# A change to a kernel

A Trainium2 kernel in Tile. Each change is traced through the code before it is run; then its result is given, and at the end why.

## The inputs

From the reference program:

~~~python
kernel_name = 'mk_adaln_ffn_d2_seqx_r4_0cfc04'
~~~

The reference program's inputs, by name, type and shape:

~~~text
x: float32 [128, 64, 512]
cond_2048: float32 [128, 512]
L0_cond_W_ih: float32 [512, 1536]
L0_cond_W_hh: float32 [512, 1536]
L0_cond_b_ih: float32 [1536]
L0_cond_b_hh: float32 [1536]
L0_ffn_weight: float32 [512, 512]
L0_ffn_bias: float32 [512]
L1_cond_b: float32 [512]
L1_ffn_gate_w: float32 [64, 512]
L1_ffn_w_gate: float32 [64, 512, 352]
L1_ffn_w_up: float32 [64, 512, 352]
L1_ffn_w_down: float32 [64, 352, 512]
L1_ffn_sw_gate: float32 [512, 704]
L1_ffn_sw_up: float32 [512, 704]
L1_ffn_sw_down: float32 [704, 512]
~~~

## The kernel

This version passes the check below. Parts that the changes do not touch are left out, as marked.

~~~python
from contextlib import ExitStack, nullcontext
import concourse.bass as bass
import concourse.tile as tile
from concourse import mybir
from concourse.masks import make_identity
from concourse._compat import with_exitstack
F32 = mybir.dt.float32
BF16 = mybir.dt.bfloat16
I32 = mybir.dt.int32
U8 = mybir.dt.uint8
F32R = mybir.dt.float32r
AF = mybir.ActivationFunctionType
ALU = mybir.AluOpType
AX = mybir.AxisListType
PSUM = bass.MemoryType.PSUM
DRAM = bass.MemoryType.DRAM
P = 128
B = 128
T = 64
D = 512
KD = D // P
NE = 64
TOPK = 6
CAP = 64
EI = 352
SI = 704
NT = B * T
NPAD = 64
TW = D + NE
DS = 16
NSL = D // 2 // DS
EPS = 1e-10
def expert_chunks():
    return [(c * P, min(P, EI - c * P)) for c in range((EI + P - 1) // P)]
# ... lines 35 to 57 left out
):
    nc = tc.nc
    dram = ctx.enter_context(tc.tile_pool(name="dram", bufs=1, space=DRAM))
    x1c = dram.tile([2 * NSL, T, B, DS], F32, name="x1c")
    tab = dram.tile([NT + NPAD, TW], F32, name="tab")
    tzd = dram.tile([2 * NSL, 2, T, DS, T // 2], F32, name="tzd")
    xts = dram.tile([T // 2, P, D], F32, name="xts")
    const = ctx.enter_context(tc.tile_pool(name="const", bufs=1))
    ident = const.tile([P, P], F32, name="ident")
    make_identity(nc, ident)
    before = const.tile([P, P], BF16, name="before")
# ... lines 69 to 78 left out
    ci = const.tile([P, 1], I32, name="ci")
    nc.gpsimd.iota(ci, pattern=[[0, 1]], base=0, channel_multiplier=1)
    c2i = const.tile([P, CAP], I32, name="c2i")
    nc.gpsimd.iota(c2i, pattern=[[2, CAP]], base=0, channel_multiplier=0)
    def load_rows(dst, src):
        return nc.sync.dma_start(out=dst, in_=src.rearrange("(k p) n -> p k n", p=P))
    conv = ExitStack()
    tzs, xcs = [], []
    cb = conv.enter_context(
        tc.tile_pool(name="cb", bufs=1, side="right", reuse_waits="tile")
    ).tile([P, D], F32, name="cb")
    def conv_buffers(i):
        cv = conv.enter_context(
            tc.tile_pool(name=f"cv{i}", bufs=1, side="right", reuse_waits="tile")
        )
        tz = cv.tile([P, 2, 2, DS, T // 2], F32, name=f"tz{i}")
        tzs.append(tz)
        xcs.append(cv.tile([P, B, DS], F32, name=f"xc{i}"))
    def clear(i):
        nc.gpsimd.memset(tzs[i], 0.0)
    NCB = 4
# ... lines 100 to 102 left out
    out_t = out[0:NT, :].rearrange("(b t) d -> t b d", t=T)
    HALVES = [(0, T // 2), (1, 0)]
    def toeplitz(q):
# ... lines 106 to 117 left out
        )
    def load_toeplitz(sl):
        for hf in range(2):
            for u, s0 in HALVES:
                (nc.sync if sl < NCB else nc.gpsimd).dma_start(
                    out=tzs[sl % NCB][2 * s0 + hf :: 2, hf, u], in_=tzd[2 * sl + hf, u, s0:]
                )
    def load_steps(sl, steps):
        for hf in range(2):
            nc.sync.dma_start(
                out=xcs[sl % NCB][2 * steps.start + hf : 2 * steps.stop : 2],
                in_=x1c[2 * sl + hf, steps],
            )
    TAIL = 2
    def load_piece(sl):
        load_toeplitz(sl)
        load_steps(sl, slice(0, T))
    LAST = 16
    grouped = []
    def conv_group(sl, g, ps):
        ps = ps.rearrange("p (j h t) -> p j h t", j=4, h=2)
        for j in range(4):
# ... lines 140 to 150 left out
    HK = KD // 2
    HD = D // 2
    gis_ = ExitStack()
    ps_gi = gis_.enter_context(tc.tile_pool(name="ps_gi", bufs=1, space=PSUM))
    with (
        tc.tile_pool(name="io0", bufs=3) as io0,
        tc.tile_pool(name="xp", bufs=2) as xpp,
        tc.tile_pool(name="gi", bufs=9) as gip,
        tc.tile_pool(name="gt", bufs=2) as gtp,
        tc.tile_pool(name="el0", bufs=2) as el0,
        tc.tile_pool(name="w0", bufs=1) as w0,
        tc.tile_pool(name="ps_gh", bufs=1, space=PSUM) as ps_gh,
        tc.tile_pool(name="ps_f", bufs=1, space=PSUM) as ps_f,
    ):
        xps, xns = {}, {}
        def load_pair(t, queue=nc.gpsimd):
            xp = xpp.tile([P, 2, KD, B], F32, name="xp")
            queue.dma_start(out=xp, in_=xT[t : t + 2].rearrange("t p k b -> p t k b"))
            xps[t] = xp
        def load_x(t):
            xn = io0.tile([P, D], F32, name="xn")
            (nc.sync if t < 3 else nc.gpsimd).dma_start(out=xn, in_=x[:, t, :])
            xns[t] = xn
        xps[0] = xpp.tile([P, 2, KD, B], F32, name="xp")
        h = el0.tile([P, D], F32, name="h")
        whh = [w0.tile([P, KD, D], F32, name=f"whh{c}") for c in range(3)]
        sgn = w0.tile([P, KD, D], F32R, name="sgn")
        bhn = w0.tile([P, D], F32, name="bhn")
        fb = w0.tile([P, D], F32, name="fb")
        scale = w0.tile([P, 1], F32, name="scale")
        zrow = w0.tile([NPAD, TW], F32, name="zrow")
        ones = w0.tile([P, P], F32, name="ones")
        part = w0.tile([P, T], F32, name="part")
        total = w0.tile([P, 1], F32, name="total")
        half = w0.tile([P, 1], F32, name="half")
        nhalf = w0.tile([P, 1], F32, name="nhalf")
        wi_ = ExitStack()
        wi = wi_.enter_context(tc.tile_pool(name="wi", bufs=1))
        bi = wi.tile([P, 3 * D], F32, name="bi")
        wih = [
            [wi.tile([P, HK, D], F32, name=f"wih{c}{k}") for k in range(2)] if c else
            [[wi.tile([P, HK, HD], F32, name=f"wih0{k}{n}") for n in range(2)] for k in range(2)]
            for c in range(3)
        ]
        def block(c, k, n):
            return wih[c][k][:, :, n * HD : (n + 1) * HD] if c else wih[c][k][n]
        xc0 = xcs[0].rearrange("p b e -> p (b e)")
        cols = [slice(c * D, (c + 1) * D) for c in range(3)]
        def repeated(dst, row):
            nc.sync.dma_start(out=dst, in_=row.partition_broadcast(P))
        def load_block(k, n):
            load_rows(wih[0][k][n], w_ih[k * HD : (k + 1) * HD, n * HD : (n + 1) * HD])
        def load_half(c, k):
            load_rows(wih[c][k], w_ih[k * HD : (k + 1) * HD, cols[c]])
# ... lines 205 to 217 left out
        for c in (0, 2, 1):
            repeated(bi[:, cols[c]], b_ih[cols[c]])
            if c != 2:
                bh[c] = el0.tile([P, D], F32, name="r")
# ... lines 222 to 236 left out
        ps = ps_f.tile([P, D], F32, name="psf")
# ... lines 238 to 240 left out
        def prepare(c):
            w11, w12, w21, w22 = (block(c, k, n) for k in range(2) for n in range(2))
            t1, t2, t4 = (wi.tile([P, HK, HD], F32, name=f"t{n}{c}") for n in (1, 2, 4))
            in_order(nc.vector.tensor_sub, t1, w12, w11)
            in_order(nc.vector.tensor_sub, t2, w22, t1)
            in_order(nc.vector.tensor_sub, w12, w22, w12)
            in_order(nc.vector.tensor_sub, t4, w21, t2)
            wsum[c] = {1: w11, 2: w21, 3: w22, 4: t4, 5: t1, 6: t2, 7: w12}
        summed, chain = [], []
        def in_order(op, *operands):
            with tc.issue_after(summed[-1].ins) if summed else nullcontext():
                summed.append(op(*operands))
        def first_biases(t):
            for c in (0, 2, 1):
                b = bi[:, cols[c]]
                if t == 0 and c in bh:
                    in_order(nc.vector.tensor_add, b, b, bh[c])
                in_order(nc.vector.tensor_add, gis[t, c], gis[t, c], b)
        def first_products(c, xp):
            for t in range(2):
                gis[t, c] = gip.tile([P, 2, HD], F32, name="gi").rearrange("p h d -> p (h d)")
            accs = {}
            for k in range(2):
                for n in range(2):
                    for t in range(2):
                        if k == 0:
                            accs[t, n] = ps_gi.tile(
# ... lines 268 to 284 left out
        def pair_operands(t):
            xp = xps.pop(t)
            x11, x12 = xp[:, 0, :HK], xp[:, 0, HK:]
            x21, x22 = xp[:, 1, :HK], xp[:, 1, HK:]
            s = xpp.tile([P, 3, HK, B], F32, name="xs")
            s1, s2, s4 = s[:, 0], s[:, 1], s[:, 2]
            engine = nc.gpsimd
            engine.tensor_add(s1, x21, x22)
            engine.tensor_sub(s2, s1, x11)
            engine.tensor_sub(x21, x11, x21)
            engine.tensor_sub(s4, x12, s2)
            return {1: x11, 2: x12, 3: s4, 4: x22, 5: s1, 6: s2, 7: x21}
        class Chunk:
            def __init__(self, t, c, ops):
                self.c, self.ops, self.ws = c, ops, wsum[c]
                self.g = [gip.tile([P, 2, HD], F32, name="gi") for _ in range(2)]
                gis[t, c], gis[t + 1, c] = (g.rearrange("p h d -> p (h d)") for g in self.g)
                self.ps = {}
            def product(self, n):
# ... lines 304 to 312 left out
                if first:
                    self.ps[name] = ps_gi.tile([P, D], F32, name=name)[:, :HD]
# ... lines 315 to 327 left out
                both = ps.unsqueeze(1).to_broadcast([P, 2, HD])
                b = bi[:, cols[self.c]].rearrange("p (h d) -> p h d", h=2)
                if n == 1:
                    self.p1 = gtp.tile([P, 2, HD], F32, name="p1")
                    add(self.p1, both, b)
                elif n == 6:
                    self.u2 = gtp.tile([P, 2, HD], F32, name="u2")
                    add(self.u2, both, self.p1)
                elif n == 7:
                    self.u3 = gtp.tile([P, HD], F32, name="u3")
# ... lines 338 to 346 left out
        def input_gates():
            prev = None
            xp = xps.pop(0)
            for c in (0, 2, 1):
# ... lines 351 to 358 left out
            for t in range(2, T, 2):
                ops = pair_operands(t)
                for c in (0, 2, 1):
                    cur = Chunk(t, c, ops)
                    for n in (1, 6, 7, 3, 2, 4, 5):
                        which = prev if n == 3 else cur
                        if which:
                            which.product(n)
                            yield
                    prev = cur
            prev.product(3)
            yield
        def turned_up(src):
            ps = ps_f.tile([P, D], F32, name="psf").rearrange("p (k b) -> p k b", k=KD)
            for k in range(KD):
                nc.tensor.transpose(ps[:, k, :], src[:, k * P : (k + 1) * P], ident)
            return ps
        def transposed(src):
            ps = turned_up(src)
            hT = el0.tile([P, KD, B], F32, name="hT")
            nc.scalar.copy(hT, ps)
            return hT
        def parts(hT):
            hi = el0.tile([P, KD, B], F32R, name="hhi")
            nc.scalar.copy(hi, hT)
            lo = el0.tile([P, KD, B], F32R, name="hlo")
            nc.vector.tensor_sub(lo, hT, hi)
            return hi, lo
        def ffn(t, pieces, i=None):
            xn = xns.pop(t)
            if t < 3:
                with tc.issue_after(i.ins):
                    nc.vector.tensor_add(xn, xn, fb)
            else:
                nc.gpsimd.tensor_add(xn, xn, fb)
            ps = ps_f.tile([P, D], F32, name="psf")
            for i, piece in enumerate(pieces):
                for k in range(KD):
                    nc.tensor.matmul(
                        ps,
                        piece[:, k, :],
                        sgn[:, k, :],
                        start=(i == 0 and k == 0),
                        stop=(i == 1 and k == KD - 1),
                    )
            if t < T - TAIL:
                x1 = io0.tile([P, D], F32, name="x1")
# ... lines 406 to 408 left out
            if t < T - TAIL:
                nc.sync.dma_start(
                    out=x1c[:, T - 1 - t, :, :].rearrange("q b e -> b q e"),
                    in_=x1.rearrange("b (q e) -> b q e", e=DS),
                )
            if t == T - 1 - TAIL:
                for sl in range(2):
                    load_steps(sl, slice(0, LAST))
                for sl in range(2, NCB):
                    load_piece(sl)
            (nc.gpsimd if t >= T - TAIL else nc.sync).dma_start(out=out_t[t], in_=x1)
            if t == T - 1 - LAST:
                for sl in range(2):
                    load_toeplitz(sl)
                    load_steps(sl, slice(LAST, T))
        stream = input_gates()
        load_x(0)
# ... lines 426 to 430 left out
        def ternary():
            for k in range(KD):
                with tc.issue_after(chain[-1].ins):
                    nc.vector.tensor_reduce(
                        part[:, k * T // KD : (k + 1) * T // KD],
# ... lines 436 to 442 left out
            ps_s = ps_f.tile([P, D], F32, name="psf")
            nc.tensor.matmul(ps_s[:, 0:1], ones, total, start=True, stop=True)
            nc.vector.tensor_scalar(scale, ps_s[:, 0:1], 1.0 / (D * D), None, ALU.mult)
            nc.vector.tensor_scalar(half, scale, EPS, 0.5, ALU.add, ALU.mult)
            nc.vector.tensor_scalar(nhalf, half, -1.0, None, ALU.mult)
            for k in range(KD):
                yield
                neg = el0.tile([P, D], F32, name="z")
                nc.vector.tensor_scalar(neg, wf[:, k, :], nhalf, None, ALU.is_lt)
                nc.vector.scalar_tensor_tensor(sgn[:, k, :], wf[:, k, :], half, neg, ALU.is_gt, ALU.subtract)
        for t in range(T):
            if t + 1 < T:
                load_x(t + 1)
            if t % 2 == 0 and 4 <= t + 4 < T:
                load_pair(t + 4)
            if t == 1:
                clear(0)
                clear(1)
            if 2 <= t < 2 * NSL + 2:
                toeplitz(t - 2)
            if t == T - TAIL:
# ... lines 464 to 467 left out
                tail = conv.enter_context(
                    tc.tile_pool(name="tail", bufs=1, side="right", reuse_waits="tile")
                )
                xl = tail.tile([P, TAIL, D], F32, name="xl")
                tap = tail.tile([P, TAIL, D], F32, name="tap")
                for j in range(TAIL):
                    nc.gpsimd.dma_start(out=tap[:, j], in_=cond[B - 1 - j].partition_broadcast(P))
                last += [xl, tap]
            ps_g = []
            for c in (0, 2, 1):
                ps = ps_gh.tile([P, D], F32, name=f"psgh{c}")
# ... lines 479 to 484 left out
            r = el0.tile([P, D], F32, name="r")
# ... lines 486 to 492 left out
            elif t == 1:
                for _ in range(3):
                    next(signs, None)
            n = el0.tile([P, D], F32, name="n")
            nc.vector.tensor_add(n, ps_n, bhn)
# ... lines 498 to 500 left out
            z = el0.tile([P, D], F32, name="z")
            nc.vector.tensor_add(z, ps_z, gis.pop((t, 1)))
            nc.scalar.activation(z, z, AF.Sigmoid)
            h_new = el0.tile([P, D], F32, name="h")
# ... lines 505 to 509 left out
            for j in range(11 - t % 2):
                next(stream, None)
                if t == 0 and j in (0, 4, 8):
                    next(signs)
            h = h_new
# ... lines 515 to 517 left out
        early = [
            conv_group(0, g, ps_gi.tile([P, D], F32, name=f"ps{n}")) for g, n in enumerate("xyw")
        ]
        with tc.issue_after(grouped[-1].ins):
            turned = turned_up(h)
        early.append(conv_group(0, 3, ps_gi.tile([P, D], F32, name="psz")))
        pieces = parts(turned)
        with tc.issue_after(grouped[-1].ins):
            ffn(T - 1, pieces)
    TH = T // 2
    cum = ctx.enter_context(tc.tile_pool(name="cum", bufs=1)).tile([P, T, NE], U8, name="cum")
    first = ExitStack()
    hids = []
    for h_ in (1, 0):
        hids.insert(
            0,
            first.enter_context(tc.tile_pool(name=f"hid{h_}", bufs=1)).tile(
                [P, TH, D], F32, name=f"hid{h_}"
            ),
        )
    def hid(t):
        return hids[t // TH][:, t % TH, :]
    xl, tap = last
    def tail_products():
        nc.vector.tensor_mul(tap[:, 1], tap[:, 1], xl[:, 0])
        nc.vector.tensor_tensor(
            xl, xl, tap[:, 0].unsqueeze(1).to_broadcast([P, TAIL, D]), ALU.mult
        )
        nc.vector.tensor_add(xl[:, 1], xl[:, 1], tap[:, 1])
    copy = conv.enter_context(tc.tile_pool(name="copy", bufs=1)).tile([P, 4, 2 * DS], F32, name="copy")
    def store_first(d, rows=None):
        for t in range(4):
            nc.gpsimd.dma_start(
                out=tab_t[t, :, d], in_=hid(t)[:, d] if rows is None else rows[:, t]
            )
    cb_h = cb.rearrange("p (q h d) -> p q h d", h=2, d=DS)
    with tc.tile_pool(name="ps_c", bufs=4, space=PSUM) as ps_c:
        for sl in range(NSL):
            if sl >= NCB:
                load_piece(sl)
            if sl == NSL - 1:
                store_first(slice(0, 2 * DS * (NSL - 2)))
                store_first(slice(2 * DS * (NSL - 2), 2 * DS * (NSL - 1)))
            for g in range(DS // 4):
                if early:
                    ps = early.pop(0)
                else:
                    ps = conv_group(sl, g, ps_c.tile([P, D], F32, name="psc"))
                d = slice(g * 4, g * 4 + 4)
                for th in range(2):
                    nc.vector.tensor_tensor(
                        hids[th][:, :, 2 * DS * sl : 2 * DS * (sl + 1)].rearrange(
                            "p t (h d) -> p t h d", h=2
                        )[:, :, :, d],
                        ps[:, :, :, th * TH : (th + 1) * TH].rearrange("p j h t -> p t h j"),
                        cb_h[:, sl, :, d].unsqueeze(1).to_broadcast([P, TH, 2, 4]),
                        ALU.add,
                    )
            if sl >= NCB:
                if sl == NCB:
                    tail_products()
                d = slice(0 if sl == NCB else 2 * DS * sl, 2 * DS * (sl + 1))
                nc.vector.tensor_add(
                    hids[1][:, TH - TAIL :, d], hids[1][:, TH - TAIL :, d], xl[:, :, d]
                )
            if sl == NSL - 1:
                nc.scalar.copy(copy, hids[0][:, :4, D - 2 * DS :])
                store_first(slice(D - 2 * DS, D), copy)
    conv.close()
    gis_.close()
    w1 = ctx.enter_context(tc.tile_pool(name="w1", bufs=1, side="right", reuse_waits="tile"))
    sh = ctx.enter_context(tc.tile_pool(name="sh", bufs=1, side="right"))
    shu = ctx.enter_context(tc.tile_pool(name="shu", bufs=2, side="right"))
    ps_gu = ctx.enter_context(tc.tile_pool(name="ps_gu", bufs=1, space=PSUM))
    ps_y = ctx.enter_context(tc.tile_pool(name="ps_y", bufs=2, space=PSUM))
    full = SI // P
    rest = SI - full * P
    swd = w1.tile([P, full, D], F32, name="swd")
    st4 = w1.tile([P, HK, full * P], F32, name="st4")
    st2 = w1.tile([P, HK, full * P], F32, name="st2")
    st1 = w1.tile([P, HK, full * P], F32, name="st1")
    gw = w1.tile([P, KD, NE], F32, name="gw")
    load_rows(gw, gateT)
    swr = w1.tile([P, KD, 2, rest], F32, name="swr")
    load_rows(swr[:, :, 0, :], sw_gate[:, full * P :])
    load_rows(swr[:, :, 1, :], sw_up[:, full * P :])
    swg = w1.tile([P, KD, full * P], F32, name="swg")
    load_rows(swg, sw_gate[:, : full * P])
    swu = w1.tile([P, KD, full * P], F32, name="swu")
    loaded = load_rows(swu, sw_up[:, : full * P])
    swdr = w1.tile([P, D], F32, name="swdr")
    sws = {1: swg[:, :HK], 2: swg[:, HK:], 3: swu[:, HK:], 4: st4, 5: st1, 6: st2, 7: swu[:, :HK]}
    def prepare_shared(c):
        w11, w12, w21, w22, t4, t1, t2 = (
            w[:, :, c * P : (c + 1) * P]
            for w in (sws[1], sws[7], sws[2], sws[3], st4, st1, st2)
        )
        nc.vector.tensor_sub(t1, w12, w11)
        nc.vector.tensor_sub(t2, w22, t1)
        nc.vector.tensor_sub(w12, w22, w12)
        return nc.vector.tensor_sub(t4, w21, t2)
    NB = 4
    marks = []
    products = []
    def behind(instructions, when=True):
        return tc.issue_after(instructions[-1].ins) if when and instructions else nullcontext()
    NI = T // NB
    QT = NB // 2 * P
    xrows = {}
    def rows_of(i):
        if i in xrows:
            return xrows[i]
        return hids[i * NB // TH][:, i * NB % TH : i * NB % TH + NB, :]
    def winograd(n, accs, lhs, rhs, k0=0):
        name = {1: "x", 2: "x", 6: "y", 7: "w", 4: "w", 5: "z", 3: "z"}[n]
        first = n in (1, 6, 7, 5)
        if first:
            accs[name] = (
                ps_y.tile([P, D], F32, name="y")
                if n == 6
                else ps_gu.tile([P, D], F32, name=f"ps{name}")
            )[:, :QT]
        ps = accs[name]
        for k in range(HK):
            r = rhs(k)
            i = nc.tensor.matmul(
                ps.rearrange("p (j b) -> p j b", b=P) if len(r.shape) == 3 else ps,
                lhs(k),
                r,
                start=(first and k == 0),
                stop=(k == HK - 1),
                skip_group_check=not first,
            )
        products.append(i)
        return ps
    add, mul = nc.vector.tensor_add, nc.vector.tensor_mul
    class Block:
        def __init__(self, c, ops, aT):
            self.c, self.ops, self.aT, self.accs = c, ops, aT[:, c], {}
        def product(self, n):
            ps = winograd(
                n,
                self.accs,
                lambda k: sws[n][:, k, self.c * P : (self.c + 1) * P],
                lambda k: self.ops[n][:, k],
            )
            one, two = self.aT[:, :QT], self.aT[:, QT:]
            if n == 1:
                self.u2 = shu.tile([P, QT], F32, name="u2")
                nc.scalar.copy(self.u2, ps)
            elif n == 6:
                add(self.u2, self.u2, ps)
            elif n == 7:
                self.u3 = sh.tile([P, QT], F32, name="u3")
                self.summed = add(self.u3, ps, self.u2)
            elif n == 5:
                add(two, ps, self.u3)
                mul(two, two, self.g2)
            elif n == 2:
                self.g1 = sh.tile([P, QT], F32, name="g1")
                nc.scalar.activation(self.g1, ps, AF.Silu)
            elif n == 4:
                self.g2 = sh.tile([P, QT], F32, name="g2")
# ... lines 681 to 685 left out
    PLAIN = 2
    sds, downs = {}, []
    def prepare_down():
        t = sh.tile([P, 3 * D], F32, name="space")
        t1, t2, t4 = (
            t[:, n * D : (n + 1) * D].rearrange("p (k d) -> p k d", k=HK) for n in range(3)
        )
        w11, w12 = swd[:, :HK, :HD], swd[:, :HK, HD:]
        w21, w22 = swd[:, HK : 2 * HK, :HD], swd[:, HK : 2 * HK, HD:]
        nc.vector.tensor_sub(t1, w12, w11)
        nc.vector.tensor_sub(t2, w22, t1)
        nc.vector.tensor_sub(w12, w22, w12)
        nc.vector.tensor_sub(t4, w21, t2)
        sds.update({1: w11, 2: w21, 3: w22, 4: t4, 5: t1, 6: t2, 7: w12})
    class Down:
        def __init__(self, p, aT, aTr, space):
            self.p, self.aT, self.aTr, self.accs = p, aT, aTr, {}
            self.steps = [slice(p * QT + j * P, p * QT + (j + 1) * P) for j in range(2)]
            s1, s2 = (
                space[:, (6 + n) * QT : (7 + n) * QT].rearrange("p (k b) -> p k b", k=HK)
                for n in range(2)
            )
            x11, x12 = (aT[:, h_ * HK : (h_ + 1) * HK, self.steps[0]] for h_ in range(2))
            x21, x22 = (aT[:, h_ * HK : (h_ + 1) * HK, self.steps[1]] for h_ in range(2))
            add(s1, x21, x22)
            nc.vector.tensor_sub(s2, s1, x11)
# ... lines 712 to 714 left out
        def last_sum(self):
            s4 = sh.tile([P, QT], F32, name="g1").rearrange("p (k b) -> p k b", k=HK)
            nc.vector.tensor_sub(s4, self.x12, self.ops[6])
            self.ops[3] = s4
        def product(self, n):
            ps = winograd(
                n, self.accs, lambda k: self.ops[n][:, k], lambda k: sds[n][:, k]
            )
            if n == 1:
                self.u2 = shu.tile([P, QT], F32, name="u2")
                nc.scalar.copy(self.u2, ps)
                add(self.u2, self.u2, self.accs["y"])
            elif n == 7:
                self.u3 = sh.tile([P, QT], F32, name="u3")
                add(self.u3, ps, self.u2)
            elif n == 5:
                self.v = sh.tile([P, QT], F32, name="g2")
                downs.append(add(self.v, ps, self.u3))
        def block(self, name):
            if name == "v":
                self.accs["v"] = ps_y.tile([P, D], F32, name="y")[:, :QT]
            j, half_ = self.places[name]
            nc.tensor.matmul(
                self.accs[name],
                self.aT[:, full - 1, self.steps[j]],
                swd[:, full - 1, half_ * HD : (half_ + 1) * HD],
                start=(name == "v"),
                stop=False,
                skip_group_check=name != "v",
            )
        places = {"x": (0, 0), "v": (1, 1), "z": (0, 1), "w": (1, 0)}
        def finish(self, rows, sums):
            for name in ("x", "v", "z", "w"):
                j, half_ = self.places[name]
                part = slice(j * rest, (j + 1) * rest)
                nc.tensor.matmul(
                    self.accs[name],
                    self.aTr[part, self.p],
                    swdr[part, half_ * HD : (half_ + 1) * HD],
                    start=False,
                    stop=True,
                    skip_group_check=name != "v",
                )
            for name, more in (("x", None), ("v", self.v), ("z", self.u2), ("w", self.u2)):
                j, half_ = self.places[name]
                cols = slice(half_ * HD, (half_ + 1) * HD)
                dst = rows[:, 2 * self.p + j, cols]
                if sums is not None:
                    old = sums[:, 2 * self.p + j, cols]
                    if more is not None:
                        add(old, old, more)
                    add(old, self.accs[name], old)
                elif more is None:
                    nc.scalar.copy(dst, self.accs[name])
                else:
                    add(dst, self.accs[name], more)
    def sums_space(i):
        if i < PLAIN:
            return sh.tile([P, 3 * D], F32, name="space")
        if i < NI // 2:
            return rows_of(i - 2).rearrange("p j d -> p (j d)")
        return esp.tile([P, 4 * D], F32, name="es")
    def shared(i, sums=None):
        rows = rows_of(i).rearrange("p j (k b) -> p k j b", k=KD)
        x11, x12 = rows[:, :HK, :2], rows[:, HK:, :2]
        x21, x22 = rows[:, :HK, 2:], rows[:, HK:, 2:]
        space = sums_space(i)
        s = space[:, : 3 * D].rearrange("p (n k j b) -> p n k j b", n=3, k=HK, j=2)
        s1, s2, s4 = s[:, 0], s[:, 1], s[:, 2]
        with behind(marks if i == 0 else downs):
            nc.vector.tensor_add(s1, x21, x22)
        marks.append(nc.vector.tensor_sub(s2, s1, x11))
        if i == PLAIN:
            prepare_down()
        gu = ps_y.tile([P, D], F32, name="y")
# ... lines 790 to 797 left out
        aT = sh.tile([P, full, NB * P], F32, name="aT")
        sg = aT[rest:, full - 1]
        nc.scalar.activation(sg, gu[:rest], AF.Silu)
        aTr = sh.tile([P, 2, P], F32, name="aTr")
        def rest_values():
            for j in range(2):
                part = slice(j * rest, (j + 1) * rest)
                a, b = (
                    v.rearrange("n (p j b) -> n p j b", p=2, j=2)[:, :, j] for v in (sg, gu[rest:])
                )
                mul(aTr[part], a, b)
# ... lines 809 to 811 left out
        yield
        prev = None
        for c in range(full):
            cur = Block(c, ops, aT)
            for n in (1, 6, 7, 3, 2, 4, 5):
                which = prev if n == 3 else cur
                if which:
                    with behind(products, i == 0 and c < 2):
                        which.product(n)
                    yield
                if n == 7 and c == 0:
                    with tc.issue_after(cur.summed.ins):
                        rest_values()
                if n == 7 and i == 0 and c + 1 < full:
                    prepare_shared(c + 1)
            prev = cur
        if i >= PLAIN:
            after = Down(0, aT, aTr, space)
        prev.product(3)
        yield
        if i < PLAIN:
            for p in range(2):
                ys = [
                    ps_y.tile([P, D], F32, name="y")
                    if p == 0
                    else ps_gu.tile([P, D], F32, name=f"ps{'wz'[j]}")
                    for j in range(2)
                ]
                for cs in (range(full - 1), range(full - 1, full)):
                    for j in range(2):
                        for c in cs:
# ... lines 843 to 850 left out
                for j in range(2):
                    part = slice(j * rest, (j + 1) * rest)
                    nc.tensor.matmul(ys[j], aTr[part, p], swdr[part], start=False, stop=True)
                for j in range(2):
                    nc.scalar.copy(hid(i * NB + 2 * p + j), ys[j])
        else:
            for p in range(2):
# ... lines 858 to 869 left out
                    after = Down(1, aT, aTr, space)
                yield
                down.product(3)
                for name in ("x", "w", "z"):
                    down.block(name)
                down.finish(rows_of(i), sums)
                if sums is not None:
                    for t in range(i * NB + 2 * p, i * NB + 2 * p + 2):
                        nc.sync.dma_start(out=out_t[t], in_=sums[:, t % NB])
                yield
    PIECES = 7 * full + 9
    def add_shared(i):
        for t in range(i * NB, i * NB + NB):
            nc.gpsimd.dma_start(out=out_t[t], in_=rows_of(i)[:, t % NB], accum_op=ALU.add)
    with (
        tc.tile_pool(name="sm", bufs=1) as sm,
        tc.tile_pool(name="ps_t1", bufs=2, space=PSUM) as ps_t1,
        tc.tile_pool(name="ps_l", bufs=1, space=PSUM) as ps_l,
    ):
        sc = sm.tile([P, NB, NE + 2], F32, name="sc")
        nc.gpsimd.memset(sc[:, :, NE:], -1.0)
        def turn(t):
            if t in (2, 3):
                ps = ps_y.tile([P, D], F32, name="y")
            else:
                ps = ps_t1.tile([P, D], F32, name="pst1")
            ps = ps.rearrange("p (k b) -> p k b", k=KD)
            for k in range(KD):
                last = nc.tensor.transpose(ps[:, k, :], hid(t)[:, k * P : (k + 1) * P], ident)
            return ps, last
        def route(its, turned={}):
            for i in its:
                for t in range(i * NB, i * NB + NB):
                    ps = turned[t] if t in turned else turn(t)[0]
                    with behind(marks, t in turned):
                        copied = nc.vector.tensor_copy(
                            hid(t).rearrange("p (k b) -> p k b", k=KD), ps
                        )
                    if t == NB - 1:
                        marks.append(copied)
                    if t >= TH:
                        nc.sync.dma_start(out=xts[t - TH], in_=hid(t))
                    yield
            lg = ps_l.tile([P, 2, 2, P], F32, name="lg")
            for n, i in enumerate(its):
                for k in range(KD):
                    for h_ in range(2):
                        nc.tensor.matmul(
                            lg[h_ * NE : (h_ + 1) * NE, n],
                            gw[:, k, :],
                            rows_of(i)[:, 2 * h_ : 2 * h_ + 2, k * P : (k + 1) * P],
                            start=(k == 0),
                            stop=(k == KD - 1),
                        )
            def logits(n):
                ls = sh.tile([P, QT], F32, name="g2").rearrange("p (j b) -> p j b", j=2)
                nc.scalar.copy(ls, lg[:, n])
                return ls
            ls = logits(0)
            yield
            for n, i in enumerate(its):
                if len(its) == 1:
                    lgT = ps_l.tile([P, 2, 2, P], F32, name="lg")[:, 0]
                else:
                    lgT = ps_t1.tile([P, D], F32, name="pst1")[:, :QT].rearrange(
# ... lines 935 to 939 left out
                nmax = sm.tile([P, NB], F32, name="nmax")
                nc.vector.tensor_reduce(nmax, lgT, AX.X, ALU.max)
                scn = sc[:, :, :NE]
                nc.vector.tensor_tensor(
                    scn, lgT, nmax.unsqueeze(2).to_broadcast([P, NB, NE]), ALU.subtract
                )
                nc.scalar.activation(scn, scn, AF.Exp)
                yield
                ssum = sm.tile([P, NB], F32, name="ssum")
                nc.vector.tensor_reduce(ssum, scn, AX.X, ALU.add)
                nc.vector.reciprocal(ssum, ssum)
                nc.vector.tensor_tensor(
                    scn, scn, ssum.unsqueeze(2).to_broadcast([P, NB, NE]), ALU.mult
                )
                yield
                top = sm.tile([P, NB, 8], F32, name="top")
                rep = sm.tile([P, NB, NE + 2], F32, name="rep")
                for a in range(2):
                    nc.sync.dma_start(
                        out=tab_t[i * NB + 2 * a : i * NB + 2 * a + 2, :, D:].rearrange(
                            "t b e -> b t e"
                        ),
                        in_=sc[:, a::2, :NE],
                    )
                for r in range(NB):
                    nc.vector.max(top[:, r], sc[:, r, :NE])
                nc.vector.memset(top[:, :, TOPK:], -1.0)
                if n + 1 < len(its):
                    ls = logits(n + 1)
                yield
                for j in range(NB):
                    t, r = i * NB + j, 2 * (j % 2) + j // 2
                    nc.vector.match_replace(rep[:, r], top[:, r], sc[:, r], -5.0)
                    if t == 0:
                        nc.vector.tensor_scalar(
                            cum[:, t, :], rep[:, r, :NE], -5.0, None, ALU.is_equal
                        )
                    else:
# ... lines 978 to 987 left out
        def put_rows(i):
            if i < NI:
                with tc.issue_after(loaded.ins):
                    for t in range(i * NB, i * NB + NB):
                        (nc.gpsimd if i == 1 else nc.sync).dma_start(
                            out=tab_t[t, :, :D], in_=hid(t)
                        )
        for i in range(1, 3):
            put_rows(i)
        load_rows(swd, sw_down[: full * P, :])
        for j in range(2):
            nc.sync.dma_start(out=swdr[j * rest : (j + 1) * rest, :], in_=sw_down[full * P :, :])
        ahead = route([0])
        for _ in range(NB):
            next(ahead)
        with tc.issue_after(marks[-1].ins):
            marks.append(prepare_shared(0))
        second = {}
        for t in (NB, NB + 1):
            second[t], last = turn(t)
        with tc.issue_after(last.ins):
            next(ahead)
        for i in range(NI // 2):
            put_rows(2 * i + 3)
            put_rows(2 * i + 4)
            def routing():
                if i == 0:
                    yield from ahead
                its = [r for r in (2 * i + 1, 2 * i + 2) if r < NI]
                yield from route(its, second if i == 0 else {})
            routing_ = routing()
            done = 0
            for n, _ in enumerate(shared(i)):
                if done * PIECES <= n * 20:
                    with behind(products or marks, i == 0):
                        next(routing_, None)
                    done += 1
            for _ in routing_:
                pass
            add_shared(i)
    first.close()
    slots = ctx.enter_context(tc.tile_pool(name="slots", bufs=1, reuse_waits="tile"))
    xrp = []
    def row_buffer(side):
        xrp.append(
            ctx.enter_context(
                tc.tile_pool(name=f"xr{len(xrp)}", bufs=1, side=side, reuse_waits="tile")
            )
        )
    def load_xrows(i):
        if i < NI:
            xrows[i] = xrp[i % 2].tile([P, NB, D], F32, name="xr")
            nc.sync.dma_start(
                out=xrows[i], in_=xts[i * NB - TH : (i + 1) * NB - TH].rearrange("t p d -> p t d")
            )
    row_buffer("left")
    load_xrows(NI // 2)
    esp = ctx.enter_context(tc.tile_pool(name="es", bufs=1, reuse_waits="tile"))
    wexs = []
    def expert_buffers(side):
        wexs.append(
            ctx.enter_context(
                tc.tile_pool(name=f"wex{len(wexs)}", bufs=1, side=side, reuse_waits="tile")
            )
        )
# ... lines 1053 to 1058 left out
    def load_gate_up(q):
        if q < NE // 2:
            for e in (2 * q, 2 * q + 1):
                wg = wexs[e % 4].tile([P, KD, EI], F32, name="wg")
                load_rows(wg, w_gate[e])
                wu = wexs[e % 4].tile([P, KD, EI], F32, name="wu")
                load_rows(wu, w_up[e])
                weights[e] = [wg, wu]
    def load_down(q):
        if q < NE // 2:
            for e in (2 * q, 2 * q + 1):
                wd = wexs[e % 4].tile([P, len(ech), D], F32, name="wd")
                load_rows(wd[:, :efull, :], w_down[e, : efull * P, :])
                nc.sync.dma_start(out=wd[:n_last, efull, :], in_=w_down[e, efull * P :, :])
                weights[e].append(wd)
    weights = {}
    for q in range(2):
        load_gate_up(q)
        load_down(q)
    load_xrows(NI // 2 + 1)
    NPAIR = NE // 2
    QB = 7
    NB_ = (NPAIR + QB - 1) // QB
    W = T + 3
    idxp = slots.tile([P, NPAIR], I32, name="idxp")
    idxo = slots.tile([CAP, NPAIR], I32, name="idxo")
    with (
        tc.tile_pool(name="cnt", bufs=1, reuse_waits="tile") as cn,
        tc.tile_pool(name="oh", bufs=2, reuse_waits="tile") as ohp,
        tc.tile_pool(name="le", bufs=2, reuse_waits="tile") as lep,
        tc.tile_pool(name="ps_b", bufs=1, space=PSUM) as ps_bp,
        tc.tile_pool(name="ps_n", bufs=2, space=PSUM) as ps_n,
    ):
        def span(g):
            return g * QB, min(QB, NPAIR - g * QB)
        def count_slots():
            bf = cn.tile([P, 1], F32, name="bf")
            nc.vector.tensor_copy(bf, ci)
            cf = cn.tile([P, 1], F32, name="cf")
            nc.vector.tensor_copy(cf, bf)
            nc.vector.tensor_scalar(cf[CAP:], cf[CAP:], float(CAP), None, ALU.subtract)
            c2 = cn.tile([P, CAP], BF16, name="c2")
            nc.vector.tensor_copy(c2, c2i)
            nrow = cn.tile([P, NE], BF16, name="nrow")
            nc.vector.tensor_copy(nrow, cum[:, T - 1, :])
            ps_b = ps_bp.tile([P, NE], F32, name="psb")
            nc.tensor.matmul(ps_b, before, nrow, start=True, stop=True)
            carry = cn.tile([P, NE], BF16, name="carry")
            nc.vector.tensor_scalar(carry, ps_b, float(CAP + 1), None, ALU.min)
            shift = cn.tile([P, NE], F32, name="shift")
            nc.vector.scalar_tensor_tensor(shift, carry, -2.0, nrow, ALU.mult, ALU.subtract)
            shiftb = cn.tile([P, NE], BF16, name="shiftb")
            nc.vector.tensor_scalar(shiftb, shift, 1.0, None, ALU.add)
            pos = cn.tile([P, W, NE], BF16, name="pos")
# ... lines 1113 to 1119 left out
            cnt = cn.tile([P, NPAIR], F32, name="cnt")
            row = cn.tile([P, NPAIR], F32, name="row")
            one = cn.tile([P, NPAIR], F32, name="one")
            def mark(g):
# ... lines 1124 to 1126 left out
                far = ohp.tile([P, 2 * QB, CAP], BF16, name="far")
# ... lines 1128 to 1133 left out
                inrow = ohp.tile([P, 2 * QB, CAP], BF16, name="inrow")
# ... lines 1135 to 1144 left out
            for g in range(NB_):
                q0, nq = span(g)
                inrow = marks.pop(g)
                found = ps_n.tile([P, QB, W], F32, name="found")
# ... lines 1149 to 1157 left out
                thr = lep.tile([P, QB], F32, name="thr")
# ... lines 1159 to 1161 left out
                le = lep.tile([P, QB, T], F32, name="le")
# ... lines 1163 to 1175 left out
            past = cn.tile([P, 1], F32, name="past")
# ... lines 1177 to 1190 left out
    gat = ctx.enter_context(tc.tile_pool(name="gat", bufs=3, reuse_waits="tile"))
    ex = ctx.enter_context(tc.tile_pool(name="ex", bufs=2, reuse_waits="tile"))
    ps_e = ctx.enter_context(tc.tile_pool(name="ps_e", bufs=1, space=PSUM))
    def gather(q):
        rows = gat.tile([P, TW], F32, name="rows")
        nc.gpsimd.indirect_dma_start(
            out=rows,
            out_offset=None,
            in_=tab,
            in_offset=bass.IndirectOffsetOnAxis(ap=idxp[:, q : q + 1], axis=0),
        )
        return rows
    halves = [slice(j * CAP, (j + 1) * CAP) for j in range(2)]
    gathered = {0: gather(0), 1: gather(1)}
    class Pair:
        def __init__(self, q):
            self.q = q
        def inputs(self):
# ... lines 1209 to 1211 left out
            ps = ps_e.tile([P, D], F32, name="py").rearrange("p (k b) -> p k b", k=KD)
            for k in range(KD):
                nc.tensor.transpose(ps[:, k, :], rows[:, k * P : (k + 1) * P], ident)
            self.xeT = ex.tile([P, KD, P], F32, name="xeT")
            i = nc.vector.tensor_copy(self.xeT, ps)
            self.rw = ex.tile([P, 1], F32, name="rw")
# ... lines 1218 to 1222 left out
        def gate_up(self):
# ... lines 1224 to 1226 left out
            pg = ps_e.tile([P, EI], F32, name="pg")
            pu = ps_e.tile([P, EI], F32, name="pu")
# ... lines 1229 to 1238 left out
            self.a = a = ex.tile([P, EI], F32, name="a")
            nc.scalar.activation(a, pg, AF.Silu)
            nc.vector.scalar_tensor_tensor(a, a, self.rw, pu, ALU.mult, ALU.mult)
        def turn(self):
            load_gate_up(self.q + 2)
            ps = ps_e.tile([P, D], F32, name="py").rearrange("p (k b) -> p k b", k=KD)
            for c, (i0, n) in enumerate(ech):
                nc.tensor.transpose(ps[:n, c, :], self.a[:, i0 : i0 + n], ident)
            self.aeT = aeT = ex.tile([P, len(ech), P], F32, name="aeT")
            nc.vector.tensor_copy(aeT[:, :efull, :], ps[:, :efull, :])
            nc.vector.tensor_copy(aeT[:n_last, efull, :], ps[:n_last, efull, :])
        def down(self):
            q = self.q
            py = ps_e.tile([P, D], F32, name="py")
# ... lines 1253 to 1262 left out
            ys = ex.tile([P, D], F32, name="ys")
# ... lines 1264 to 1274 left out
    EPIECES = 3 * NPAIR + 1
# ... lines 1276 to 1292 left out
    SPREAD = 23
    slot = due = 0
    for i in range(NI // 2 + 1, NI):
        n = i - NI // 2 - 1
        sums = None
        if i == NI - 1:
            sums = xrp[(i + 1) % 2].tile([P, NB, D], F32, name="xr")
# ... lines 1300 to 1310 left out
def kernel(**inputs):
# ... lines 1312 to 1314 left out
    def arr(a):
        return np.ascontiguousarray(np.asarray(a))
# ... lines 1317 to 1320 left out
    ins = {
        "x": arr(x),
        "xT": arr(x.transpose(1, 2, 0).reshape(T, KD, P, B).transpose(0, 2, 1, 3)),
        "cond": arr(cond),
        "taps": taps,
        "w_ih": arr(inputs["L0_cond_W_ih"]),
# ... lines 1327 to 1342 left out
    for name, a in ins.items():
        arrays[f"in_{name}_dram"] = a
        args.append(
            nc.dram_tensor(
# ... lines 1347 to 1349 left out
    args.append(nc.dram_tensor("out_0_dram", (NT + NPAD, D), F32, kind="ExternalOutput").ap())
# ... lines 1351 to 1355 left out
~~~

## The check

Each version is built for the chip and then run in the instruction-level simulator with its race detector on. The run must end, and the outputs must be finite and agree with the reference within bounds. A version can fail by a data race, a semaphore race, a deadlock, NaN or inf, wrong values, a read of memory that it has not written, or a refusal by the build. The simulator fills memory that was never written with NaN and refuses most reads of bytes that still belong to an earlier tile. Tile gives a tile its slot at its first write; tiles of one tag take their slots in the order in which the code first writes them, while other ready work may be reordered; a deadlock over slots is found when the kernel is built.

## Change 1, to the kernel above

~~~diff
--- before.py
+++ after.py
@@ -544,7 +544,7 @@
             xl, xl, tap[:, 0].unsqueeze(1).to_broadcast([P, TAIL, D]), ALU.mult
         )
         nc.vector.tensor_add(xl[:, 1], xl[:, 1], tap[:, 1])
-    copy = conv.enter_context(tc.tile_pool(name="copy", bufs=1)).tile([P, 4, 2 * DS], F32, name="copy")
+    copy = tap[:, 0, : 16 * DS].rearrange("p (t d) -> p t d", t=4)
     def store_first(d, rows=None):
         for t in range(4):
             nc.gpsimd.dma_start(
@@ -556,8 +556,7 @@
             if sl >= NCB:
                 load_piece(sl)
             if sl == NSL - 1:
-                store_first(slice(0, 2 * DS * (NSL - 2)))
-                store_first(slice(2 * DS * (NSL - 2), 2 * DS * (NSL - 1)))
+                store_first(slice(0, D - 4 * DS))
             for g in range(DS // 4):
                 if early:
                     ps = early.pop(0)
@@ -580,9 +579,11 @@
                 nc.vector.tensor_add(
                     hids[1][:, TH - TAIL :, d], hids[1][:, TH - TAIL :, d], xl[:, :, d]
                 )
-            if sl == NSL - 1:
-                nc.scalar.copy(copy, hids[0][:, :4, D - 2 * DS :])
-                store_first(slice(D - 2 * DS, D), copy)
+            for n in range(2):
+                if sl == NSL - 2 + n:
+                    d = slice(2 * DS * sl, 2 * DS * (sl + 1))
+                    nc.scalar.copy(copy[:, :, n * 2 * DS : (n + 1) * 2 * DS], hids[0][:, :4, d])
+        store_first(slice(D - 4 * DS, D), copy)
     conv.close()
     gis_.close()
     w1 = ctx.enter_context(tc.tile_pool(name="w1", bufs=1, side="right", reuse_waits="tile"))
@@ -596,22 +597,31 @@
     st4 = w1.tile([P, HK, full * P], F32, name="st4")
     st2 = w1.tile([P, HK, full * P], F32, name="st2")
     st1 = w1.tile([P, HK, full * P], F32, name="st1")
+    swg, swu = [None, None], [None, None]
+    others = slice(P, full * P)
+    for which, sw in enumerate((swg, swu)):
+        sw[1] = w1.tile([P, KD, (full - 1) * P], F32, name=f"sw{which}")
     gw = w1.tile([P, KD, NE], F32, name="gw")
     load_rows(gw, gateT)
     swr = w1.tile([P, KD, 2, rest], F32, name="swr")
     load_rows(swr[:, :, 0, :], sw_gate[:, full * P :])
     load_rows(swr[:, :, 1, :], sw_up[:, full * P :])
-    swg = w1.tile([P, KD, full * P], F32, name="swg")
-    load_rows(swg, sw_gate[:, : full * P])
-    swu = w1.tile([P, KD, full * P], F32, name="swu")
-    loaded = load_rows(swu, sw_up[:, : full * P])
+    for which, sw, src in ((0, swg, sw_gate), (1, swu, sw_up)):
+        sw[0] = w1.tile([P, KD, P], F32, name=f"sw{which}first")
+        load_rows(sw[0], src[:, :P])
+    for sw, src in ((swg, sw_gate), (swu, sw_up)):
+        loaded = load_rows(sw[1], src[:, others])
     swdr = w1.tile([P, D], F32, name="swdr")
-    sws = {1: swg[:, :HK], 2: swg[:, HK:], 3: swu[:, HK:], 4: st4, 5: st1, 6: st2, 7: swu[:, :HK]}
+    sums_ = {4: st4, 5: st1, 6: st2}
+    blocks = {1: (swg, 0), 2: (swg, 1), 3: (swu, 1), 7: (swu, 0)}
+    def weights_of(n, c):
+        if n in sums_:
+            return sums_[n][:, :, c * P : (c + 1) * P]
+        sw, h_ = blocks[n]
+        at = max(c - 1, 0) * P
+        return sw[min(c, 1)][:, h_ * HK : (h_ + 1) * HK, at : at + P]
     def prepare_shared(c):
-        w11, w12, w21, w22, t4, t1, t2 = (
-            w[:, :, c * P : (c + 1) * P]
-            for w in (sws[1], sws[7], sws[2], sws[3], st4, st1, st2)
-        )
+        w11, w12, w21, w22, t4, t1, t2 = (weights_of(n, c) for n in (1, 7, 2, 3, 4, 5, 6))
         nc.vector.tensor_sub(t1, w12, w11)
         nc.vector.tensor_sub(t2, w22, t1)
         nc.vector.tensor_sub(w12, w22, w12)
@@ -658,7 +668,7 @@
             ps = winograd(
                 n,
                 self.accs,
-                lambda k: sws[n][:, k, self.c * P : (self.c + 1) * P],
+                lambda k: weights_of(n, self.c)[:, k],
                 lambda k: self.ops[n][:, k],
             )
             one, two = self.aT[:, :QT], self.aT[:, QT:]
@@ -764,6 +774,8 @@
                     if more is not None:
                         add(old, old, more)
                     add(old, self.accs[name], old)
+                    if self.p == 1:
+                        nc.sync.dma_start(out=out_t[(NI - 1) * NB + 2 + j, :, cols], in_=old)
                 elif more is None:
                     nc.scalar.copy(dst, self.accs[name])
                 else:
@@ -823,7 +835,8 @@
                     with tc.issue_after(cur.summed.ins):
                         rest_values()
                 if n == 7 and i == 0 and c + 1 < full:
-                    prepare_shared(c + 1)
+                    with tc.issue_after(cur.summed.ins):
+                        prepare_shared(c + 1)
             prev = cur
         if i >= PLAIN:
             after = Down(0, aT, aTr, space)
@@ -873,7 +886,7 @@
                 for name in ("x", "w", "z"):
                     down.block(name)
                 down.finish(rows_of(i), sums)
-                if sums is not None:
+                if sums is not None and p == 0:
                     for t in range(i * NB + 2 * p, i * NB + 2 * p + 2):
                         nc.sync.dma_start(out=out_t[t], in_=sums[:, t % NB])
                 yield
~~~

### Trace

1. The hunks, in order.
- H1: `copy` loses its pool and becomes a view `tap[:, 0, : 16 * DS]` of the SBUF tile `tap`, rearranged with t=4.
- H2: two `store_first` calls at `sl == NSL - 1` merge into `slice(0, D - 4 * DS)`; reads `hids[0]`, writes `tab`.
- H3: the ScalarE copy into `copy` runs at `sl` = NSL-2 and NSL-1; `store_first(slice(D - 4 * DS, D), copy)` moves after the loop.
- H4: `swg`, `swu` in pool `w1` split into tags `sw0`, `sw1` (chunks 1 to 4) and `sw0first`, `sw1first` (chunk 0); `weights_of` replaces `sws`; `loaded` is reassigned.
- H5: `Block.product` takes `lhs` from `weights_of`.
- H6: `Down.finish` adds DMAs to `out_t` when `sums is not None` and `self.p == 1`.
- H7: `prepare_shared(c + 1)` goes under `tc.issue_after(cur.summed.ins)`.
- H8: the whole-row store of `sums` is kept for `p == 0` only.

2. Constants. DS = 16, NSL = 512 // 2 // 16 = 16, TH = 32, KD = 4, HK = 2, HD = 256, full = 704 // 128 = 5, rest = 64, NB = 4, NI = 16.

3. H1 shape. `tap` is [128, 2, 512] fp32. `tap[:, 0, :256]` with t=4 gives [128, 4, 64], bytes 0 to 1023 of each partition. The store needs 4 × 64 columns, which equals 4·DS per step. In range.

4. H1 aliasing: can the copy overwrite `tap[:, 0]` before it is read? The reader is `nc.vector.tensor_tensor(xl, xl, tap[:, 0]...)` in `tail_products`, called at `sl == NCB`, which is 4. The new writes come at `sl` = 14 and 15, later in program order, through the same tile name. The earlier writer, the GpSimd DMA `out=tap[:, j]`, precedes that reader. Tile derives write-after-read and write-after-write edges from one tile's access history, so the ScalarE copy waits for the VectorE read. After trip 4 the printed loop reads `xl` only: `hids[1][...] += xl[:, :, d]`. No later printed line needs the old values of `tap[:, 0]`.

5. H1 lifetime. `tap` lives in pool `tail`, entered on `conv`. The new `store_first(..., copy)` stands inside `with tc.tile_pool(name="ps_c"...)`, before `conv.close()`. Its release therefore depends on the four store DMAs as accessors. `w1`, on the same side, is declared `reuse_waits="tile"`, as `tail` is. `shu` and `sh` lack that option, as before; the `tap` accesses are all traced ahead of the close. The removed pool `copy` takes with it its own release waits, and the close order on `conv` stays last-in first-out.

6. H2 and H3 coverage of `tab_t[0:4, :, :D]`. Before: [0, 448), [448, 480), [480, 512). After: [0, 448) and [448, 512).
- The first store is traced at the start of `sl` = 15; columns below 448 come from trips 0 to 13, already written.
- `sl` = 14, n = 0: d = [448, 480), destination `copy[:, :, 0:32]`, after the four `g` groups of that trip wrote those `hids[0]` columns.
- `sl` = 15, n = 1: d = [480, 512), destination `copy[:, :, 32:64]`.
- `sl` = 7: neither 14 nor 15 matches, nothing is issued.
- Final store: `rows[:, t]` is [128, 64], destination `tab_t[t, :, 448:512]`, 64 columns.
All 256 elements of `copy` are written before the read. The tail addition touches `hids[1]` only, so rows 0 to 3 are final when copied. `route` later overwrites `hid(0..3)`; that write follows the ScalarE reads on the same tile. SBUF to SBUF on ScalarE and SBUF to DRAM from GpSimd, fp32 both sides, are legal.

7. H4 space. Before: 2 × 4 × 640 × 4 B = 20480 B per partition. After: 2 × 4 × 512 × 4 = 16384 B plus 2 × 4 × 128 × 4 = 4096 B, again 20480 B. No growth; each tag is distinct, so with `bufs=1` no tile waits for another's slot.

8. H4 loads. `sw[0]` takes source columns [0, 128); `sw[1]` takes `others` = [128, 640), 512 columns into a [128, 4, 512] tile. `swg` pairs with `sw_gate`, `swu` with `sw_up` in both loops. `loaded` ends as the `sw_up` load into `sw1`, on the sync queue, the last of the `sw_gate`/`sw_up` loads as before; `put_rows` uses it for ordering only.

9. `weights_of` against `sws`. Old: 1 = `swg[:, :HK]`, 2 = `swg[:, HK:]`, 3 = `swu[:, HK:]`, 7 = `swu[:, :HK]`, 4/5/6 = `st4`/`st1`/`st2`. New `blocks`: 1 (swg, 0), 2 (swg, 1), 3 (swu, 1), 7 (swu, 0). The same.
- c = 0: `sw[0][:, :, 0:128]`, source columns [0, 128).
- c = 1: `sw[1]`, at = 0, source [128, 256).
- c = 4: at = 384, local [384, 512), source [512, 640).
The order (1, 7, 2, 3, 4, 5, 6) equals the old (sws[1], sws[7], sws[2], sws[3], st4, st1, st2). In H5, `[:, k]` yields [128, 128]; the lambda is called inside `product`, so `n` is current. The in-place `w12 = w22 - w12` still runs once per chunk, for chunk 0 before the loop over `i` and for chunks 1 to 4 at `i == 0`. The left-out parts of `shared` and `product` cannot be checked for a leftover `sws`, `swg` or `swu`; the printed uses are all replaced.

10. H7: can the ordering edge close a cycle? `cur.summed` is `add(self.u3, ps, self.u2)` on VectorE, set in `product(7)` of the same trip for every c from 0 to 3. It precedes `prepare_shared(c + 1)` in program order. It needs products 1, 6, 7 of chunk c, which need weights of chunk c only. The slot of `u3` is freed by product 5 of chunk c-1, traced earlier. The edge points forward; chunk c+1's matmuls of products 4, 5, 6 and 7 still depend on the subtractions by data.

11. H6 and H8. `sums` is set only at `i == NI - 1` = 15. For p = 1 the old rows were t = 62, 63 from `sums[:, 2]`, `sums[:, 3]`. New: `places` gives x (0,0), v (1,1), z (0,1), w (1,0); row `60 + 2 + j`, so x writes row 62 [0, 256), v row 63 [256, 512), z row 62 [256, 512), w row 63 [0, 256). `old` is `sums[:, 2 + j, cols]`, [128, 256], matching `out_t[t, :, cols]`. The four blocks are disjoint and cover both rows. Each DMA follows the last `add(old, ...)` of its block on the tile `xr`. For p = 0, rows 60 and 61 keep the old store. Earlier accesses to rows 62, 63, such as the store in `ffn`, precede these on the same tensor and give write-after-write edges. How `sums` is filled is left out.

12. Weighing. No step reached a fault. The riskiest new access is the ScalarE write into `tap[:, 0]`; it is closed by `if sl == NCB: tail_products()`, which places the last read ten trips earlier on the same tile, and by the store standing before `conv.close()`. The residual risk is the changed tile order in `w1` and the longer life of `tap`. The version is expected to pass.

Verdict before the run: it passes the check (chance of passing: 85 in 100).

### Result

The version passed the check. It also gave the right result on a Trainium2 chip.

## Why change 1 passed

A near version deadlocked:

~~~text
DeadlockException: Deadlock detected!
Tile sw_7973 (needed by I-7974, InstDMACopy from kernel.py::84) is waiting for a slot of tag 'sw' (without tag= or offset=, a tile's tag is its name) of pool 'w1' (bufs=1); all of that tag's slots are held by sw_7971.
If the tiles on a line above must be live at the same time, raise bufs= for their tag or give some of them another tag.
  line 1364, in kernel: with tile.TileContext(nc) as tc:
~~~

From that version to this one:

~~~diff
--- before.py
+++ after.py
@@ -600,6 +600,6 @@
     swg, swu = [None, None], [None, None]
     others = slice(P, full * P)
-    for sw in (swg, swu):
-        sw[1] = w1.tile([P, KD, (full - 1) * P], F32, name="sw")
+    for which, sw in enumerate((swg, swu)):
+        sw[1] = w1.tile([P, KD, (full - 1) * P], F32, name=f"sw{which}")
     gw = w1.tile([P, KD, NE], F32, name="gw")
     load_rows(gw, gateT)
@@ -607,6 +607,6 @@
     load_rows(swr[:, :, 0, :], sw_gate[:, full * P :])
     load_rows(swr[:, :, 1, :], sw_up[:, full * P :])
-    for sw, src in ((swg, sw_gate), (swu, sw_up)):
-        sw[0] = w1.tile([P, KD, P], F32, name="sw")
+    for which, sw, src in ((0, swg, sw_gate), (1, swu, sw_up)):
+        sw[0] = w1.tile([P, KD, P], F32, name=f"sw{which}first")
         load_rows(sw[0], src[:, :P])
     for sw, src in ((swg, sw_gate), (swu, sw_up)):
~~~

The change could most easily have broken where `swg` and `swu` were split into four tiles in `w1`, a pool with `bufs=1`. The message states the rule: "without tag= or offset=, a tile's tag is its name", and a tag has `bufs` slots.

All four tiles must be live together. `prepare_shared(0)` reads `swg[0]` and `swu[0]` in one instruction (`t1 = w12 - w11`), and `weights_of` returns these tiles on every trip of `shared`. The lines `name=f"sw{which}"` and `name=f"sw{which}first"` give four tags, so each tile owns a slot: 2 × 8192 B + 2 × 2048 B = 20480 B per partition, as before.

The near version named all four "sw". By the stated first-write order, the load of `swg[0]` took the only slot, and the next load, of `swu[0]`, waited. So `sw_7971` is likely `swg[0]`, and `sw_7973`, needed by DMA `I-7974` in `load_rows`, is likely `swu[0]`. The slot is released only after the readers of `swg[0]` finish, and one of them needs `swu[0]`: a cycle. The build found it, so no program existed to reach a chip.

In the kernel before the change the distinct names "swg" and "swu" gave the same protection.

The trace in hindsight. Step 7 decided it: "each tag is distinct, so with `bufs=1` no tile waits for another's slot". The near version shows this was the live risk, though step 12 ranked the write into `tap[:, 0]` first.

The pass and the correct chip result settle the doubts of step 12 about tile order in `w1` and the longer life of `tap`. Step 9 rested on left-out lines for leftover uses of `sws`, step 11 on the left-out filling of `sums`, and step 5 on the behaviour of `reuse_waits="tile"`; the runs close all three.

To carry over. When a change splits a tile into several created in a loop, check that the tiles that are live together have distinct names or tags, or that `bufs=` for their tag covers their number.
